# A change to a kernel

A Trainium2 kernel in raw Bass. Each change is traced through the code before it is run; then its result is given, and at the end why.

## The inputs

From the reference program:

~~~python
kernel_name = 'mk_xattn_seq_d1_seqx_r2_03d48e'
~~~

The reference program's inputs, by name, type and shape:

~~~text
x: float32 [4, 1024, 1024]
ctx_2048: float32 [4, 1601, 1024]
mask_Bx1xSxS2_ff0: float32 [4, 1, 1024, 1601]
L0_xattn_Wq: float32 [1024, 1024]
L0_xattn_bq: float32 [1024]
L0_xattn_Wk: float32 [1024, 256]
L0_xattn_bk: float32 [256]
L0_xattn_Wv: float32 [1024, 256]
L0_xattn_bv: float32 [256]
L0_xattn_Wo: float32 [1024, 1024]
L0_xattn_bo: float32 [1024]
L0_xattn_gamma: float32 [1024]
L0_xattn_beta: float32 [1024]
~~~

## The kernel

This version passes the check below. Parts that the changes do not touch are left out, as marked.

~~~python
from contextlib import ExitStack
import numpy as np
import concourse.bass as bass
from concourse import mybir
F32 = mybir.dt.float32
F32R = mybir.dt.float32r
ALU = mybir.AluOpType
ACT = mybir.ActivationFunctionType
P = 128
B, L, H = 4, 1024, 1024
S = 1601
NH, KVH, HD = 32, 8, 32
G = NH // KVH
KV = KVH * HD
KT = H // P
SCALE = float(HD) ** -0.5
EPS = 1e-6
XC = 512
NXC = B * L // XC
NCC = -(-B * S // XC)
LQ = 512
NLQ = B * L // LQ
NSTEP = NLQ * KVH
ST = -(-S // P)
SLAST = S - (ST - 1) * P
STACK = 3 * HD
# ... lines 27 to 37 stand in the diff
    mask_flat = mask.rearrange("b o l s -> (b o l) s")
    out_flat = out.rearrange("b l h -> (b l) h")
    q_dram = nc.dram_tensor("q_parts", [NLQ, KVH, 2, P, LQ], F32, kind="Internal").ap()
    k_dram = nc.dram_tensor("k_parts", [2, KV, B * S], F32, kind="Internal").ap()
    v_dram = nc.dram_tensor("v_rows", [B * S, KV], F32, kind="Internal").ap()
    a_dram = nc.dram_tensor("weighted", [NSTEP, P, LQ], F32, kind="Internal").ap()
    d_dram = nc.dram_tensor("denominators", [NSTEP, G, LQ], F32, kind="Internal").ap()
    r_dram = nc.dram_tensor("reciprocals", [NSTEP, G, LQ], F32, kind="Internal").ap()
    with ExitStack() as whole:
        ident = whole.enter_context(nc.sbuf_tensor("ident", [P, P], F32))
        mask_size = whole.enter_context(nc.sbuf_tensor("mask_size", [P, MT], F32))
        project(nc, x_flat, ctx_flat, mask_flat, wq, bq, wk, bk, wv, bv, q_dram, k_dram, v_dram, ident, mask_size)
        wo_early = whole.enter_context(nc.sbuf_tensor("wo_early", [P, EARLY, H], F32))
        attend(nc, mask_flat, q_dram, k_dram, v_dram, a_dram, d_dram, ident, mask_size, wo, wo_early)
        output(nc, x_flat, wo, wo_early, bo, gamma, beta, a_dram, d_dram, r_dram, out_flat)
def project(nc, x_flat, ctx_flat, mask_flat, wq, bq, wk, bk, wv, bv, q_dram, k_dram, v_dram, ident, mask_size):
    XG, KG = KT, KV // P
    CG = KG + XC // P
    BESIDE = {"x": [(t,) for t in range(KT)], "ctx": [(0, 1), (2, 3), (4,), (5,), (6,), (7,)]}
    HALF = H // 2
# ... lines 58 to 60 left out
    def sums(kind, c):
        return c * CG if kind == "ctx" else c * XG + NCC * CG
# ... lines 63 to 66 left out
    def bank(kind, par, g):
        return ((par * CG if kind == "ctx" else NCC * CG) + g) % 4
    def final(kind, c):
# ... lines 70 to 81 left out
    with ExitStack() as held:
        def sb(name, shape, dt=F32):
            return held.enter_context(nc.sbuf_tensor(name, shape, dt))
        def sem(name):
            return held.enter_context(nc.semaphore(name))
# ... lines 87 to 101 left out
        turned = [held.enter_context(nc.psum_tensor(f"turned{i}", [P, XC], F32)) for i in range(2)]
# ... lines 103 to 114 left out
        turn_done = sem("turn_done")
# ... lines 116 to 123 left out
        mask_in = [sem(f"mask_tile_in{i}") for i in range(2)]
# ... lines 125 to 130 left out
        def _(sp):
            def load(kind, c, half):
                u = chunk(kind, c)
                if not (isinstance(u, int) and u == 0):
                    sp.wait_ge(turn_done, u * KT + (half - 1) * KT // 2)
                src, first = (ctx_flat, start(c)) if kind == "ctx" else (x_flat, c * XC)
                cols = slice(half * HALF, (half + 1) * HALF)
                sp.dma_start(rows[:, :, cols], src[bass.ds(first, XC), cols].rearrange("(t p) h -> p t h", p=P)).then_inc(rows_in[half], 16)
            def load_mask(c, j):
                tile = c * MPC + j
                sp.wait_ge(mask_sized, tile + 1)
                sp.dma_start(landing[:, j % 2 * S:(j % 2 + 1) * S], mask_flat[bass.ds(tile * P, P), :]).then_inc(mask_in[j % 2], 16)
# ... lines 143 to 161 left out
        def _(pe):
            pe.sem_inc(sum_done, 1)
            pe.wait_ge(ident_done, 1)
            def turn(u, t):
# ... lines 166 to 168 left out
                for a in range(XC // P):
                    last = nc.tensor.transpose(turned[t % 2][:, a * P:(a + 1) * P], rows[:, a, t * P:(t + 1) * P], ident[:])
                last.then_inc(turn_done, 1)
            def three(acc, pairs):
                for n, (lhs, rhs) in enumerate(pairs):
                    last = nc.tensor.matmul(acc, lhs, rhs, start=(n == 0), stop=(n == len(pairs) - 1))
                last.then_inc(sum_done, 1)
            def step(kind, c, par):
                u = chunk(kind, c)
                hi, lo = t_hi[par], t_lo[par]
                for g, beside in enumerate(BESIDE[kind]):
# ... lines 180 to 184 left out
                    pe.wait_ge(sum_read, sums(kind, c) + (g + 1))
# ... lines 186 to 208 left out
        def _(act):
# ... lines 210 to 217 left out
            def split_weights_hi(pieces):
                for n in pieces:
                    act.wait_ge(w_in[n % LAND], n // LAND * 16 + 16)
                    nc.scalar.copy(w_pieces[n][1], landed(n)).then_inc(w_hi_done, 1)
            load_weights(range(LAND))
            def split_hi(u, t, par):
                act.wait_ge(turn_done, u * KT + (t + 1))
                nc.scalar.copy(t_hi[par][:, t, :], turned[t % 2][:]).then_inc(hi_done, 1)
# ... lines 226 to 255 left out
        def _(dve):
            dve.sem_inc(lo_done, 2)
            dve.sem_inc(sum_read, 4)
            dve.sem_inc(mask_sized, 2)
            def split_lo(u, t, par):
                dve.wait_ge(hi_done, u * KT + (t + 1))
                nc.vector.tensor_tensor(t_lo[par][:, t, :], turned[t % 2][:], t_hi[par][:, t, :].bitcast(F32), ALU.subtract).then_inc(lo_done, 1)
            def split_weights_lo(pieces):
                for n in pieces:
                    _, hi, lo = w_pieces[n]
# ... lines 266 to 268 left out
            def look_through(c, j):
                dve.wait_ge(mask_in[j % 2], c * (8 * MPC) + (j // 2 + 1) * 16)
                dve.sem_inc(mask_seen, 1)
                nc.vector.tensor_reduce(mask_size[:, bass.ds(c * MPC + j, 1)], landing[:, j % 2 * S:(j % 2 + 1) * S], mybir.AxisListType.X, ALU.max,
                                        apply_absolute_value=True).then_inc(mask_sized, 1)
            def step(kind, c, par):
                u, n0 = chunk(kind, c), sums(kind, c)
                for g, beside in enumerate(BESIDE[kind]):
# ... lines 277 to 291 left out
                    else:
# ... lines 293 to 295 left out
                        nc.vector.tensor_tensor(v_out[j % 2][:], acc[:, 0:KV], bv_row[:], ALU.add).then_inc(sum_read, 1)
# ... lines 297 to 307 left out
        def _(pool):
            nc.gpsimd.memset(ident[:], 0.0).then_inc(ident_zero, 1)
# ... lines 310 to 312 left out
            for i in range(2):
                pool.sem_inc(part_free[i], 1)
                pool.sem_inc(v_free[i], 1)
            def step(kind, c, par):
                p0 = parts(kind, c)
                for g in range(XG if kind == "x" else KG):
                    pool.wait_ge(part_lo, p0 + (g + 1))
                    for n, part in enumerate((o_hi, o_lo)):
                        if kind == "x":
                            dst = q_dram[bass.ds(c, 1), g, n].rearrange("a p l -> (a p) l")
                        else:
                            dst = k_dram[n, g * P:(g + 1) * P, bass.ds(start(c), XC)]
                        pool.dma_start(dst, part[g % 2][:].bitcast(F32)).then_inc(part_stored, 16)
                    pool.wait_ge(part_stored, p0 * 32 + 32 * (g + 1))
                    pool.sem_inc(part_free[g % 2], 1)
                if kind == "ctx":
                    for j in range(XC // P):
                        pool.wait_ge(sum_read, sums(kind, c) + (KG + j + 1 + 4))
                        pool.dma_start(v_dram[bass.ds(start(c) + j * P, P), :], v_out[j % 2][:]).then_inc(v_stored, 16)
                        pool.wait_ge(v_stored, c * (16 * XC // P) + 16 * (j + 1))
                        pool.sem_inc(v_free[j % 2], 1)
            all_chunks(pool, step)
def attend(nc, mask_flat, q_dram, k_dram, v_dram, a_dram, d_dram, ident, mask_size, wo, wo_early):
    QUAD = 4
# ... lines 337 to 364 stand in the diff
    with ExitStack() as held:
        def sb(name, shape, dt=F32):
            return held.enter_context(nc.sbuf_tensor(name, shape, dt))
# ... lines 368 to 392 stand in the diff
        flag_done = sem("flag_done")
        mask_in = [sem(f"mask_in{i}") for i in range(NLT)]
# ... lines 395 to 405 stand in the diff
        lo_copied = sem("shift_lo_copied")
        shift_in = [sem(f"shift_in{i}") for i in range(QB)]
# ... lines 408 to 413 stand in the diff
        denom_copied = sem("denom_copied")
        wo_in = sem("wo_early_in")
        sync_seen = sem("sync_seen")
        mixed_stored = [sem(f"mixed_stored{i}") for i in range(2)]
        denom_stored = [sem(f"denom_stored{i}") for i in range(2)]
        LOGITS0, MIX0, MAX0 = QB * ST * G, QB * ST, 2 * NROW
        block = held.enter_context(nc.Block())
        @block.sync
        def _(sp):
            sp.wait_ge(flag_done, 1)
            any_mask = sp.value_load(flag[0:1, 0:1], min_val=0, max_val=1)
            def load_step(b, lq, n):
                a, j = b * NB + lq, n % QB
                step = a * KVH + n
                sp.wait_ge(logit_done, step * (ST * G) + ST * G)
                sp.sem_inc(sync_seen, 1)
                for r, part in enumerate((0, 1, 0)):
                    src = q_dram[bass.ds(a, 1), n, part].rearrange("a (h d) l -> (a d) h l", d=HD)
                    sp.dma_start(q_sb[j][r * HD:(r + 1) * HD].bitcast(F32), src).then_inc(qk_in[j], 16)
                for r, part in enumerate((0, 0, 1)):
                    src = k_dram[part, n * HD:(n + 1) * HD, bass.ds(b * S, S)]
                    sp.dma_start(k_sb[j][r * HD:(r + 1) * HD, 0:S].bitcast(F32), src).then_inc(qk_in[j], 16)
                sp.wait_ge(mix_done, step * ST + ST)
                sp.sem_inc(sync_seen, 1)
# ... lines 438 to 450 stand in the diff
                    sp.sem_inc(sync_seen, 1)
                    for lt in range(NLT):
                        sp.dma_start(mask_exp[:, lt, :], mask_flat[bass.ds(a * LQ + lt * P, P), :]).then_inc(mask_exp_in, 16)
            def shift(step, j):
                sp.wait_ge(lo_copied, step + 1)
                sp.sem_inc(sync_seen, 1)
                for r in range(2):
                    sp.dma_start(q_sb[j][STACK + r:STACK + r + 1].bitcast(F32).rearrange("a h (t l) -> a (h t) l", l=P),
                                 parts_t[:, r, :].bitcast(F32)).then_inc(shift_in[j], 16)
            def store(step, par):
# ... lines 461 to 466 stand in the diff
            def batch(b, first=False, last=False):
                for lq in range(NB):
                    for n in range(KVH):
                        a = b * NB + lq
                        step = a * KVH + n
                        if n == 0:
                            load_mask_exp(a)
                        ahead = lq * KVH + n + 3
                        if ahead < NB * KVH:
                            load_step(b, ahead // KVH, ahead % KVH)
                        elif not last:
                            load_step(b + 1, 0, ahead % KVH)
                        if not (first and lq == 0 and n == 0):
# ... lines 480 to 501 stand in the diff
            batch(0, first=True)
            with sp.Fori(1, B - 1) as b:
# ... lines 504 to 525 stand in the diff
                    first = weights[buffer(s, POOL[0])]
# ... lines 527 to 651 stand in the diff
                steps(True)
            with pe.Else():
                steps(False)
# ... lines 655 to 694 stand in the diff
                if m == NROW + 3:
                    copy_lo(0)
            quad_steps(0, first=True)
            with dve.Fori(1, NQUAD - 1) as quad:
                quad_steps(quad)
            quad_steps(NQUAD - 1, last=True)
        @block.scalar
        def _(act):
# ... lines 703 to 723 stand in the diff
                nc.scalar.copy(mixed_sb[s % 2][:], mixed[:]).then_inc(mixed_copied, 1)
# ... lines 725 to 743 stand in the diff
                quad_steps(quad)
            quad_steps(NQUAD - 1, last=True)
            copy_mixed(NQUAD - 1, QUAD - 1)
            copy_denominators(NQUAD - 1, QUAD - 1)
def output(nc, x_flat, wo, wo_early, bo, gamma, beta, a_dram, d_dram, r_dram, out_flat):
    NT = OQ // P
    NOB = B * L // OQ
    RING = 2 * NT
    with ExitStack() as held:
        def sb(name, shape, dt=F32):
            return held.enter_context(nc.sbuf_tensor(name, shape, dt))
        def sem(name):
            return held.enter_context(nc.semaphore(name))
        wo_late = sb("wo_late", [P, KVH - EARLY, H])
        wo_hi, wo_lo = sb("wo_hi", [P, KVH, H], F32R), sb("wo_lo", [P, KVH, H], F32R)
        bo_row, gamma_row, beta_row = sb("bo_row", [P, H]), sb("gamma_row", [P, H]), sb("beta_row", [P, H])
        a_in = [sb(f"a_in{i}", [P, KVH, OQ]) for i in range(2)]
        r_in = [sb(f"r_in{i}", [P, KVH, OQ]) for i in range(2)]
        dens = [sb(f"dens{i}", [P, steps * G * LQ // P]) for i, steps in enumerate((KVH, NSTEP - KVH))]
        a_hi = [sb(f"a_hi{i}", [P, KVH, OQ], F32R) for i in range(2)]
        a_lo = [sb(f"a_lo{i}", [P, KVH, OQ], F32R) for i in range(2)]
        total = [sb(f"total{i}", [P, H]) for i in range(RING)]
# ... lines 766 to 769 left out
        acc = [held.enter_context(nc.psum_tensor(f"acc{i}", [P, 2, 512], F32)) for i in range(RING)]
        rows_in = sem("rows_const_in")
        w_in = [sem(f"wo_in{k}") for k in range(EARLY, KVH)]
# ... lines 773 to 781 left out
        total_done = sem("total_done")
# ... lines 783 to 787 left out
        final = sem("final")
# ... lines 789 to 795 left out
        def _(sp):
# ... lines 797 to 805 left out
            def load_weighted(i, j):
                cols = slice(j * OQ, (j + 1) * OQ)
                sp.dma_start(a_in[j][:], a_dram[bass.ds(i * KVH, KVH), :, cols].rearrange("k p l -> p k l")).then_inc(a_landed[j], 16)
            def load_reciprocals(i, j):
                cols = slice(j * OQ, (j + 1) * OQ)
                for h in range(G):
                    sp.dma_start(r_in[j][h * HD:(h + 1) * HD], r_dram[bass.ds(i * KVH, KVH), h, cols].partition_broadcast(HD)).then_inc(a_landed[j], 16)
# ... lines 813 to 816 left out
            def load_x(i, j, first=False):
                for t in range(NT):
                    if not first:
                        sp.wait_ge(stored[j * NT + t], i * 16)
                    sp.dma_start(total[j * NT + t][:], x_flat[rows_of(i, j, t), :]).then_inc(x_landed[j * NT + t], 16)
# ... lines 822 to 838 left out
        def _(pe):
            pe.sem_inc(proj_done, 2 * NT)
            with pe.Fori(0, NOB // 2) as i:
                for j in range(2):
                    pe.wait_ge(a_lo_done, i * 2 + (j + 1))
                    for t in range(NT):
                        pe.wait_ge(total_done, i * RING + (j * NT + t + 1))
                        cols = slice(t * P, (t + 1) * P)
                        for n in range(2):
                            out_cols = slice(n * 512, (n + 1) * 512)
                            for k in range(KVH):
                                if t == 0 and n == 0:
                                    pe.wait_ge(w_lo_done, k + 1)
                                for m, (a, w) in enumerate(((a_hi[j], wo_hi), (a_lo[j], wo_hi), (a_hi[j], wo_lo))):
                                    last = nc.tensor.matmul(acc[j * NT + t][:, n, :], a[:, k, cols], w[:, k, out_cols], start=(k == 0 and m == 0), stop=(k == KVH - 1 and m == 2))
                        last.then_inc(proj_done, 1)
        @block.scalar
        def _(act):
            def split_weights(slices):
                for k in slices:
                    if k >= EARLY:
                        act.wait_ge(w_in[k - EARLY], 16)
                    nc.scalar.copy(wo_hi[:, k, :], raw(k)).then_inc(w_hi_done, 1)
            for k in range(EARLY, KVH):
                act.dma_start(raw(k), wo[k * P:(k + 1) * P, :]).then_inc(w_in[k - EARLY], 16)
            def split_hi(i, j):
                act.wait_ge(normed_done, i * 2 + (j + 1))
                act.wait_ge(proj_done, i * RING + (j * NT + NT))
                nc.scalar.copy(a_hi[j][:], a_in[j][:]).then_inc(a_hi_done, 1)
# ... lines 868 to 883 left out
        def _(dve):
            dve.sem_inc(total_done, RING)
# ... lines 886 to 892 left out
            def normalise(i, j):
                dve.wait_ge(a_landed[j], i * (16 + 16 * G) + (16 + 16 * G))
# ... lines 895 to 898 left out
            def norm(i, j):
                for t in range(NT):
# ... lines 901 to 904 left out
                    nc.vector.tensor_tensor(total[r][:].rearrange("p (c n) -> p c n", c=2), acc[r][:], total[r][:].rearrange("p (c n) -> p c n", c=2), ALU.add).then_inc(total_done, 1)
                    dve.wait_ge(total_done, n + (RING + 1))
                    for c in range(2):
                        nc.vector.bn_stats(stats[r][:, c, :], total[r][:, c * 512:(c + 1) * 512]).then_inc(chain, 1)
# ... lines 909 to 931 left out
        def _(pool):
# ... lines 933 to 970 left out
~~~

## The check

Each version is built for the chip and then run in the instruction-level simulator with its race detector on. The run must end, and the outputs must be finite and agree with the reference within bounds. A version can fail by a data race, a semaphore race, a deadlock, NaN or inf, wrong values, a read of memory that it has not written, or a refusal by the build. The simulator fills memory that was never written with NaN and refuses most reads of bytes that still belong to an earlier tile.

## Change 1, to the kernel above

~~~diff
--- before.py
+++ after.py
@@ -27,11 +27,10 @@
 SHIFT = STACK + 2
 OQ = 256
 MT = B * L // P
-EARLY = 3
+EARLY = 1
 FMAX = 3.0e38
 FAR = 1.0e37
-SPAD = 1604
-HALVES = ((0, 400, 400), (800, 1202, 402))
+HALVES = ((0, 400, 400), (800, S - 402, 402))
 def xattn_program(nc, x, ctx_kv, mask, wq, bq, wk, bk, wv, bv, wo, bo, gamma, beta, out):
     x_flat = x.rearrange("b l h -> (b l) h")
     ctx_flat = ctx_kv.rearrange("b s h -> (b s) h")
@@ -337,28 +336,44 @@
     NQUAD = NSTEP // QUAD
     NROW = G * LQ // P
     LEAD = 6
-    LAG = 2
-    POOL = (0, 1, 3, 4, 6, 7, 8, 9, 10)
-    REST = tuple(st for st in range(ST) if st not in POOL)
+    REST = (2, 5, 8, 11)
+    POOL = tuple(st for st in range(ST) if st not in REST)
     RINGS = (4, 2)
-    SUMS_AT = 2
-    DENSE = [st == SUMS_AT or (st - LAG) % ST in REST for st in range(ST)]
-    TURN_AT = 10
-    PACE = [(1, 1, 0, 1) if DENSE[st] else (1, 0, 0, 1) if st == TURN_AT else (1, int(st == 9), 1, 0) for st in range(ST)]
-    LO_AT = sum(map(sum, PACE[:TURN_AT]))
-    assert sum(map(sum, PACE)) == 2 * NROW
-    assert DENSE[LAG] and DENSE[(ST - 1 + LAG) % ST]
-    MIXED_AT, DENOM_AT = 2, 3
+    BASES = 2
     NPOOL = len(POOL) - 1
+    ORDER = "LMSLSLLMSLSLLMSLLSLMSLLSLLSLMSLLSLMSLLSLLSLMSLLSLMSLLSLLSLMSLLSLPMLSLSLLMSLSLTLSLMLSLLSLLSLMSLSLLLS"
+    FIRST_MIX = 2
+    LO_AT = 25
+    assert [ORDER.count(k) for k in "LSMTP"] == [ST * G, 2 * NROW, ST, 1, 1]
+    BANKS = 3
+    USES = [k for k in ORDER if k in "LTP"]
+    assert len(USES) % BANKS == 0
+    TURN, SUMS = USES.index("T"), USES.index("P")
     QB = 4
     NLT = LQ // P
     NB = L // LQ
+    def exists(step, u):
+        n, k = step * len(USES) + u, USES[u]
+        return n >= 0 and not (k == "P" and step == 0) or k == "T" and step == -1
+    def bank_before(step, u):
+        while True:
+            u -= BANKS
+            if u < 0:
+                step, u = step - 1, u + len(USES)
+            if step < -1:
+                return None
+            if exists(step, u):
+                return step, u
     def ring(st):
-        return (POOL, RINGS[0], 0) if st in POOL else (REST, RINGS[1], RINGS[0])
+        return (POOL, RINGS[0], BASES) if st in POOL else (REST[1:], RINGS[1], BASES + RINGS[0])
     def buffer(s, st):
+        if st == REST[0]:
+            return s % BASES
         tiles, size, first = ring(st)
         return first + (s * len(tiles) + tiles.index(st)) % size
     def tile_before(s, st):
+        if st == REST[0]:
+            return s - BASES, st
         tiles, size, _ = ring(st)
         n = s * len(tiles) + tiles.index(st) - size
         return n // len(tiles), tiles[n % len(tiles)]
@@ -368,25 +383,23 @@
         def sem(name):
             return held.enter_context(nc.semaphore(name))
         q_sb = [sb(f"q_sb{i}", [SHIFT, G, LQ], F32R) for i in range(QB)]
-        k_sb = [sb(f"k_sb{i}", [SHIFT, SPAD], F32R) for i in range(QB)]
+        k_sb = [sb(f"k_sb{i}", [SHIFT, S], F32R) for i in range(QB)]
         v_sb = [sb(f"v_sb{i}", [P, ST, HD]) for i in range(QB)]
-        mask_max = sb("mask_max", [P, NLT, SPAD])
+        mask_max = sb("mask_max", [P, NLT, S])
         mask_exp = sb("mask_exp", [P, NLT, S])
-        masked_row = [sb(f"masked_row{i}", [P, 2 * HALVES[i][2]]) for i in range(2)]
-        half_max = sb("half_max", [P, 2])
+        half_max = [sb(f"half_max{i}", [P, G, NLT, 2]) for i in range(2)]
         row_max = [sb(f"row_max{i}", [P, G, NLT]) for i in range(2)]
         parts_t = sb("parts_t", [NROW, 2, P], F32R)
-        weights = [sb(f"weights{i}", [P, G, LQ]) for i in range(sum(RINGS))]
+        weights = [sb(f"weights{i}", [P, G, LQ]) for i in range(BASES + sum(RINGS))]
         sum_pool = [sb(f"sum_pool{i}", [P, G, LQ]) for i in range(2)]
         ones = sb("ones", [P, HD])
         mixed_sb = [sb(f"mixed_sb{i}", [P, LQ]) for i in range(2)]
         denom_sb = [sb(f"denom_sb{i}", [P, LQ]) for i in range(2)]
-        count = sb("count", [P, 1])
+        count = half_max[0][:, 0, 0, 0:1]
         flag = sb("flag", [1, 1], mybir.dt.int32)
         score = [held.enter_context(nc.psum_tensor(f"score{i}", [P, 2, 512], F32)) for i in range(2)]
-        logit = [held.enter_context(nc.psum_tensor(f"logit{i}", [P, LQ], F32)) for i in range(2)]
+        logit = [held.enter_context(nc.psum_tensor(f"logit{i}", [P, LQ], F32)) for i in range(BANKS)]
         mixed = held.enter_context(nc.psum_tensor("mixed", [P, LQ], F32))
-        denom = held.enter_context(nc.psum_tensor("denom", [P, LQ], F32))
         const_done = sem("const_done")
         count_done = sem("count_done")
         total_done = sem("count_total")
@@ -395,11 +408,12 @@
         mask_ready = [sem(f"mask_ready{i}") for i in range(NLT)]
         mask_exp_in = sem("mask_exp_in")
         mask_exp_seen = sem("mask_exp_seen")
+        mask_max_seen = sem("mask_max_seen")
         mask_exp_ready = sem("mask_exp_ready")
         qk_in = [sem(f"qk_in{i}") for i in range(QB)]
         v_in = [sem(f"v_in{i}") for i in range(QB)]
         score_done = sem("score_done")
-        half_seen = sem("half_seen")
+        row_done = sem("row_max_done")
         max_done = sem("max_done")
         turn_done = sem("maxima_turned")
         hi_copied = sem("shift_hi_copied")
@@ -408,6 +422,9 @@
         logit_done = sem("logit_done")
         exp_done = sem("exp_done")
         pool_added = sem("pool_added")
+        pool_seen = sem("pool_seen")
+        rest_added = sem("rest_added")
+        rest_merged = sem("rest_merged")
         mix_done = sem("mix_done")
         mixed_copied = sem("mixed_copied")
         denom_done = sem("denom_done")
@@ -438,13 +455,12 @@
                 cols = slice(n * HD, (n + 1) * HD)
                 sp.dma_start(v_sb[j][:, 0:ST - 1, :], v_dram[bass.ds(b * S, (ST - 1) * P), cols].rearrange("(t p) d -> p t d", p=P)).then_inc(v_in[j], 16)
                 sp.dma_start(v_sb[j][0:SLAST, ST - 1, :], v_dram[bass.ds(b * S + (ST - 1) * P, SLAST), cols]).then_inc(v_in[j], 16)
-            def load_mask(a, lt):
-                sp.wait_ge(max_done, a * (2 * NROW * KVH) + 2 * G * (lt + 1))
-                sp.sem_inc(sync_seen, 1)
-                sp.dma_start(mask_max[:, lt, 0:S], mask_flat[bass.ds(a * LQ + lt * P, P), :]).then_inc(mask_in[lt], 16)
-            def mask_landed(a, lt):
-                sp.wait_ge(mask_in[lt], a * 16 + 16)
-                sp.sem_inc(mask_ready[lt], KVH // QUAD)
+            def load_mask_max(a):
+                with sp.If(any_mask > 0):
+                    for lt in range(NLT):
+                        sp.wait_ge(max_done, a * (2 * NROW * KVH) + 2 * G * (lt + 1))
+                        sp.sem_inc(sync_seen, 1)
+                        sp.dma_start(mask_max[:, lt, :], mask_flat[bass.ds(a * LQ + lt * P, P), :]).then_inc(mask_in[lt], 16)
             def load_mask_exp(a):
                 with sp.If(any_mask > 0):
                     sp.wait_ge(logit_done, a * (KVH * ST * G) + LOGITS0)
@@ -461,6 +477,7 @@
                 sp.wait_ge(mixed_copied, step + 1)
                 sp.sem_inc(sync_seen, 1)
                 sp.dma_start(a_dram[bass.ds(step, 1)].rearrange("a p l -> (a p) l"), mixed_sb[par][:]).then_inc(mixed_stored[par], 16)
+            def store_sums(step, par):
                 sp.wait_ge(denom_copied, step + 1)
                 sp.sem_inc(sync_seen, 1)
                 sp.dma_start(d_dram[bass.ds(step, 1)].rearrange("a h l -> (a h) l"), denom_sb[par][0:P:HD, :]).then_inc(denom_stored[par], 16)
@@ -480,22 +497,14 @@
                             store(step - 1, (n - 1) % 2)
                         final = last and lq == NB - 1
                         if n == KVH - 2 and not final:
-                            for lt in range(NLT - 1):
-                                load_mask(a + 1, lt)
-                            for lt in range(2):
-                                mask_landed(a + 1, lt)
-                            load_mask(a + 1, NLT - 1)
+                            load_mask_max(a + 1)
+                        if not (first and lq == 0 and n == 0):
+                            store_sums(step - 1, (n - 1) % 2)
                         if not (final and n == KVH - 1):
                             shift(step + 1, (n + 1) % QB)
-                        if n == KVH - 2 and not final:
-                            for lt in range(2, NLT):
-                                mask_landed(a + 1, lt)
             load_step(0, 0, 0)
-            for lt in range(NLT):
-                load_mask(0, lt)
+            load_mask_max(0)
             load_step(0, 0, 1)
-            for lt in range(NLT):
-                mask_landed(0, lt)
             load_step(0, 0, 2)
             shift(0, 0)
             sp.dma_start(wo_early[:], wo[0:EARLY * P].rearrange("(t p) n -> p t n", p=P)).then_inc(wo_in, 16)
@@ -504,22 +513,20 @@
                 batch(b)
             batch(B - 1, last=True)
             store(NSTEP - 1, 1)
+            store_sums(NSTEP - 1, 1)
             for i in range(2):
                 sp.wait_ge(mixed_stored[i], 16 + 16 * (NSTEP // 2))
                 sp.wait_ge(denom_stored[i], 16 + 16 * (NSTEP // 2))
             sp.wait_ge(wo_in, 16)
         @block.gpsimd
         def _(pool):
-            nc.gpsimd.memset(mask_max[:, :, S:SPAD], -FMAX).then_inc(const_done, 1)
-            pool.wait_ge(const_done, 1)
             nc.gpsimd.memset(ones[:], 1.0).then_inc(const_done, 1)
             for i, k in enumerate(k_sb):
-                pool.wait_ge(const_done, 2 + 2 * i)
-                nc.gpsimd.memset(k[0:STACK, S:SPAD].bitcast(F32), 0.0).then_inc(const_done, 1)
-                pool.wait_ge(const_done, 3 + 2 * i)
+                pool.wait_ge(const_done, 1 + i)
                 nc.gpsimd.memset(k[STACK:SHIFT, :].bitcast(F32), 1.0).then_inc(const_done, 1)
             def add(quad, s, n):
                 step, st = quad * QUAD + s, POOL[n + 1]
+                w = min(P, S - st * P)
                 pool.wait_ge(exp_done, quad * (QUAD * ST * G) + (s * ST + st + 1) * G)
                 if n == 0:
                     pool.wait_ge(denom_done, step + 1)
@@ -527,125 +534,172 @@
                 else:
                     pool.wait_ge(pool_added, step * NPOOL + n)
                     first = sum_pool[s % 2]
-                nc.gpsimd.tensor_tensor(sum_pool[s % 2][:], first[:], weights[buffer(s, st)][:], ALU.add).then_inc(pool_added, 1)
+                nc.gpsimd.tensor_tensor(sum_pool[s % 2][0:w], first[0:w], weights[buffer(s, st)][0:w], ALU.add).then_inc(pool_added, 1)
+            def add_rest(quad, s, k):
+                step, st = quad * QUAD + s, REST[k]
+                pool.wait_ge(exp_done, quad * (QUAD * ST * G) + (s * ST + st + 1) * G)
+                if k == 1:
+                    pool.wait_ge(mix_done, quad * (QUAD * ST) + (s * ST + REST[0] + 1 + MIX0))
+                else:
+                    pool.wait_ge(rest_added, step * (16 * (len(REST) - 1)) + 16 * (k - 1))
+                pool.sem_inc(pool_seen, 1)
+                pool.dma_start(weights[buffer(s, REST[0])][:], weights[buffer(s, st)][:], accum_op=ALU.add).then_inc(rest_added, 16)
+            def merge(step, s):
+                pool.wait_ge(pool_added, step * NPOOL + NPOOL)
+                pool.wait_ge(rest_added, step * (16 * (len(REST) - 1)) + 16 * (len(REST) - 1))
+                pool.sem_inc(pool_seen, 1)
+                pool.dma_start(sum_pool[s % 2][:], weights[buffer(s % QUAD, REST[0])][:], accum_op=ALU.add).then_inc(rest_merged, 16)
+            def sums(quad, s, first=False):
+                for n in range(NPOOL):
+                    for k, st in enumerate(REST):
+                        if k and POOL[n] < st < POOL[n + 1]:
+                            add_rest(quad, s, k)
+                    add(quad, s, n)
+                    if n == 0 and not first:
+                        merge(quad * QUAD + (s - 1), s - 1)
             pool.wait_ge(flag_done, 1)
             any_mask = pool.value_load(flag[0:1, 0:1], min_val=0, max_val=1)
-            with pool.Fori(0, NLQ) as a:
+            def clamp_max(a, lts):
+                for lt in lts:
+                    pool.wait_ge(mask_in[lt], a * 16 + 16)
+                    pool.sem_inc(mask_max_seen, 1)
+                    nc.gpsimd.tensor_scalar(mask_max[:, lt, :], mask_max[:, lt, :], -FAR, None, ALU.max).then_inc(mask_ready[lt], KVH // QUAD)
+            def clamp_exp(a):
+                pool.wait_ge(mask_exp_in, a * (16 * NLT) + 16 * NLT)
+                pool.sem_inc(mask_exp_seen, 1)
+                nc.gpsimd.tensor_scalar(mask_exp[:], mask_exp[:], -FAR, None, ALU.max).then_inc(mask_exp_ready, KVH // QUAD)
+            def queries(a, first=False, final=False):
                 with pool.If(any_mask > 0):
-                    pool.wait_ge(mask_exp_in, a * (16 * NLT) + 16 * NLT)
-                    pool.sem_inc(mask_exp_seen, 1)
-                    nc.gpsimd.tensor_scalar(mask_exp[:], mask_exp[:], -FAR, None, ALU.max).then_inc(mask_exp_ready, KVH // QUAD)
-                for q in range(KVH // QUAD):
-                    for s in range(QUAD):
-                        for n in range(NPOOL):
-                            add(a * (KVH // QUAD) + q, s, n)
+                    clamp_exp(a)
+                for n in range(KVH):
+                    if n >= KVH - 2 and not final:
+                        with pool.If(any_mask > 0):
+                            clamp_max(a + 1, range(0, 2) if n == KVH - 2 else range(2, NLT))
+                    sums(a * (KVH // QUAD) + n // QUAD, n % QUAD, first and n == 0)
+            with pool.If(any_mask > 0):
+                clamp_max(0, range(NLT))
+            queries(0, first=True)
+            with pool.Fori(1, NLQ - 1) as a:
+                queries(a)
+            queries(NLQ - 1, final=True)
+            merge(NSTEP - 1, QUAD - 1)
         @block.tensor
         def _(pe):
             pe.sem_inc(logit_done, LOGITS0)
             pe.sem_inc(mix_done, MIX0)
             pe.sem_inc(denom_done, 2)
-            pe.wait_ge(const_done, 2 + 2 * QB)
+            pe.wait_ge(const_done, 1 + QB)
             pe.wait_ge(count_done, 2)
-            nc.tensor.matmul(denom[0:1, 0:1], count[:], ones[:, 0:1], start=True, stop=True).then_inc(total_done, 1)
-            def scores(quad, m, j):
+            nc.tensor.matmul(mixed[0:1, 0:1], count, ones[:, 0:1], start=True, stop=True).then_inc(total_done, 1)
+            def scores(quad, m, j, masked):
                 buf, k = m // NROW % QB, m % NROW
                 lt, h = k // G, k % G
                 if k == 0 and j == 0:
                     pe.wait_ge(qk_in[buf], quad * 96 + 96 * (m // (NROW * QUAD) + 1))
                 if not (isinstance(quad, int) and quad * QUAD * NROW + m == 0):
                     pe.wait_ge(max_done, quad * (2 * QUAD * NROW) + (2 * m + j - 1 + MAX0))
+                if masked and h == 0 and j == 0:
+                    pe.wait_ge(mask_ready[lt], quad + (m // (QUAD * NROW) + 1))
                 s0, s1, w = HALVES[j]
                 for c, start in enumerate((s0, s1)):
-                    last = nc.tensor.matmul(score[j][:, c, 0:w], q_sb[buf][0:STACK, h, lt * P:(lt + 1) * P], k_sb[buf][0:STACK, start:start + w], start=True, stop=True)
+                    last = nc.tensor.matmul(score[j][:, c, 0:w], q_sb[buf][0:STACK, h, lt * P:(lt + 1) * P], k_sb[buf][0:STACK, start:start + w], start=True, stop=not masked, skip_group_check=masked)
+                    if masked:
+                        last = nc.tensor.matmul(score[j][:, c, 0:w], ident[:], mask_max[:, lt, start:start + w], start=False, stop=True, skip_group_check=True)
                 last.then_inc(score_done, 1)
+            def bank_free(quad, s, u):
+                step = quad * QUAD + s
+                before = bank_before(step if isinstance(step, int) else QUAD + s, u)
+                if before is None:
+                    return
+                if not isinstance(step, int):
+                    before = before[0] - QUAD, before[1]
+                    base = quad
+                else:
+                    base = 0
+                bs, bu = before
+                if USES[bu] == "L":
+                    n = bs * (ST * G) + USES[:bu].count("L")
+                    pe.wait_ge(exp_done, base * (QUAD * ST * G) + (n + 1))
+                elif USES[bu] == "T":
+                    pe.wait_ge(lo_copied, base * QUAD + (bs + 2))
+                else:
+                    pe.wait_ge(denom_copied, base * QUAD + bs)
             def turn(quad, s):
                 step = quad * QUAD + s
-                pe.wait_ge(max_done, step * (2 * NROW) + (2 * NROW + MAX0))
+                pe.wait_ge(row_done, step + 1)
                 if not (isinstance(step, int) and step == 0):
-                    pe.wait_ge(exp_done, quad * (QUAD * ST * G) + (((s - 1) * ST + TURN_AT) * G + 3))
-                nc.tensor.transpose(logit[0][0:NROW, 0:P], row_max[s % 2][:].rearrange("p h t -> p (h t)"), ident[:]).then_inc(turn_done, 1)
-            def logits(quad, s, st, h, masked):
-                n = (s * ST + st) * G + h
+                    bank_free(quad, s - 1, TURN)
+                nc.tensor.transpose(logit[TURN % BANKS][0:NROW, 0:P], row_max[s % 2][:].rearrange("p h t -> p (h t)"), ident[:]).then_inc(turn_done, 1)
+            def logits(quad, s, u, masked):
+                n = USES[:u].count("L")
+                st, h = n // G, n % G
                 if st == 0 and h == 0:
                     pe.wait_ge(shift_in[s], quad * 32 + 32)
                     if masked:
                         pe.wait_ge(mask_exp_ready, quad + 1)
-                if not (isinstance(quad, int) and quad == 0 and n < 2):
-                    pe.wait_ge(exp_done, quad * (QUAD * ST * G) + (n - 1))
-                if st == TURN_AT + 1 and h == 0:
-                    step = quad * QUAD + s
-                    pe.wait_ge(lo_copied, NSTEP if isinstance(step, int) and step == NSTEP - 1 else step + 2)
+                bank_free(quad, s, u)
                 w = min(P, S - st * P)
                 keys = slice(st * P, st * P + w)
-                bank = logit[h % 2]
+                bank = logit[u % BANKS]
                 last = nc.tensor.matmul(bank[0:w, :], k_sb[s][:, keys], q_sb[s][:, h, :], start=True, stop=not masked, skip_group_check=masked)
                 if masked:
                     for lt in range(NLT):
                         last = nc.tensor.matmul(bank[0:w, lt * P:(lt + 1) * P], mask_exp[:, lt, keys], ident[:], start=False, stop=(lt == NLT - 1), skip_group_check=True)
                 last.then_inc(logit_done, 1)
-            def sum_heads(out, lhs, rhs, w, start, stop, a=0, b=LQ):
+            def sum_heads(out, lhs, rhs, w, start, stop):
                 for h in range(G):
-                    last = nc.tensor.matmul(out[h * HD:(h + 1) * HD, a:b], lhs, rhs[0:w, h, a:b], start=start, stop=stop, skip_group_check=b - a < LQ)
+                    last = nc.tensor.matmul(out[h * HD:(h + 1) * HD, :], lhs, rhs[0:w, h, :], start=start, stop=stop)
                 return last
-            def mix(quad, tile, a=0, b=LQ):
+            def mix(quad, tile):
                 s, st = tile // ST % QUAD, tile % ST
-                if a == 0:
-                    if st == 0:
-                        pe.wait_ge(v_in[s], quad * 32 + 32)
-                        if not (isinstance(quad, int) and quad * QUAD + s == 0):
-                            pe.wait_ge(mixed_copied, quad * QUAD + s)
-                    pe.wait_ge(exp_done, quad * (QUAD * ST * G) + (tile + 1) * G)
-                w = min(P, S - st * P)
-                last = sum_heads(mixed, v_sb[s][0:w, st, :], weights[buffer(s, st)], w, st == 0, st == ST - 1, a, b)
-                if b == LQ:
-                    last.then_inc(mix_done, 1)
-            def total(quad, tile):
-                s, st = tile // ST % QUAD, tile % ST
-                if st == REST[0] and not (isinstance(quad, int) and quad * QUAD + s == 0):
-                    pe.wait_ge(denom_copied, quad * QUAD + s)
+                if st == 0:
+                    pe.wait_ge(v_in[s], (quad + tile // (QUAD * ST)) * 32 + 32)
+                    if not (isinstance(quad, int) and quad * QUAD + s == 0):
+                        pe.wait_ge(mixed_copied, quad * QUAD + s)
                 pe.wait_ge(exp_done, quad * (QUAD * ST * G) + (tile + 1) * G)
                 w = min(P, S - st * P)
-                sum_heads(denom, ones[0:w, :], weights[buffer(s, st)], w, st == REST[0], False)
-            def denominators(step, par):
-                pe.wait_ge(pool_added, step * NPOOL + NPOOL)
-                sum_heads(denom, ones[:], sum_pool[par], P, False, True).then_inc(denom_done, 1)
+                sum_heads(mixed, v_sb[s][0:w, st, :], weights[buffer(s, st)], w, st == 0, st == ST - 1).then_inc(mix_done, 1)
+            def denominators(step, s):
+                pe.wait_ge(rest_merged, step * 16 + 16)
+                sum_heads(logit[SUMS % BANKS], ones[:], sum_pool[s % 2], P, True, True).then_inc(denom_done, 1)
             def quad_steps(quad, masked, first=False, last=False):
                 for s in range(QUAD):
-                    k = 0
-                    for st in range(ST):
-                        tile = s * ST + st
-                        for h in range(G):
-                            logits(quad, s, st, h, masked)
-                            if h == 1:
-                                if st == SUMS_AT and not (first and s == 0):
-                                    denominators(quad * QUAD + (s - 1), (s - 1) % 2)
-                                if (tile - LAG) % ST in REST and not (first and tile < LAG):
-                                    total(quad, tile - LAG)
-                            if h == 2 and DENSE[st] and not (first and tile < LAG):
-                                mix(quad, tile - LAG)
-                            if h == G - 1 and st == TURN_AT and not (last and s == QUAD - 1):
+                    u = k = 0
+                    tile = s * ST - FIRST_MIX
+                    for work in ORDER:
+                        if work == "L":
+                            logits(quad, s, u, masked)
+                        elif work == "T":
+                            if not (last and s == QUAD - 1):
                                 turn(quad, s + 1)
-                            for _ in range(PACE[st][h]):
-                                m = NROW * (s + 1) + LEAD + k // 2
-                                if not (last and m >= QUAD * NROW):
-                                    scores(quad, m, k % 2)
-                                k += 1
-                            if h % 2 and not DENSE[st] and not (first and tile < LAG):
-                                mix(quad, tile - LAG, h // 2 * LQ // 2, (h // 2 + 1) * LQ // 2)
+                        elif work == "P":
+                            if not (first and s == 0):
+                                bank_free(quad, s, u)
+                                denominators(quad * QUAD + (s - 1), s - 1)
+                        elif work == "M":
+                            if not (first and tile < 0):
+                                mix(quad, tile)
+                            tile += 1
+                        else:
+                            m = NROW * (s + 1) + LEAD + k // 2
+                            if not (last and m >= QUAD * NROW):
+                                scores(quad, m, k % 2, masked)
+                            k += 1
+                        u += work in "LTP"
             def steps(masked):
                 for m in range(NROW + LEAD):
                     for j in range(2):
-                        scores(0, m, j)
+                        scores(0, m, j, masked)
                     if m == NROW + 1:
                         turn(0, 0)
                 quad_steps(0, masked, first=True)
                 with pe.Fori(1, NQUAD - 1) as quad:
                     quad_steps(quad, masked)
                 quad_steps(NQUAD - 1, masked, last=True)
-                for tile in range(QUAD * ST - LAG, QUAD * ST):
-                    total(NQUAD - 1, tile)
+                for tile in range(QUAD * ST - FIRST_MIX, QUAD * ST):
                     mix(NQUAD - 1, tile)
-                denominators(NSTEP - 1, 1)
+                pe.wait_ge(exp_done, NSTEP * ST * G)
+                denominators(NSTEP - 1, QUAD - 1)
             pe.wait_ge(flag_done, 1)
             any_mask = pe.value_load(flag[0:1, 0:1], min_val=0, max_val=1)
             with pe.If(any_mask > 0):
@@ -655,40 +709,33 @@
         @block.vector
         def _(dve):
             dve.sem_inc(max_done, MAX0)
-            nc.vector.tensor_reduce(count[:], mask_size[:], mybir.AxisListType.X, ALU.max).then_inc(count_done, 1)
+            nc.vector.tensor_reduce(count, mask_size[:], mybir.AxisListType.X, ALU.max).then_inc(count_done, 1)
             dve.wait_ge(count_done, 1)
-            nc.vector.tensor_scalar(count[:], count[:], 0.0, None, ALU.not_equal).then_inc(count_done, 1)
+            nc.vector.tensor_scalar(count, count, 0.0, None, ALU.not_equal).then_inc(count_done, 1)
             dve.wait_ge(total_done, 1)
-            nc.vector.tensor_scalar(flag[:], denom[0:1, 0:1], 0.0, None, ALU.not_equal).then_inc(flag_done, 1)
-            dve.wait_ge(const_done, 2 + 2 * QB)
+            nc.vector.tensor_scalar(flag[:], mixed[0:1, 0:1], 0.0, None, ALU.not_equal).then_inc(flag_done, 1)
+            dve.wait_ge(const_done, 1 + QB)
             def maxima(quad, m, j):
                 k = m % NROW
-                lt, h = k // G, k % G
                 n = quad * (2 * QUAD * NROW) + 2 * m
-                if h == 0 and j == 0:
-                    dve.wait_ge(mask_ready[lt], quad + (m // (QUAD * NROW) + 1))
                 dve.wait_ge(score_done, n + (j + 1))
-                if j:
-                    dve.wait_ge(max_done, n + (1 + MAX0))
-                dve.sem_inc(half_seen, 1)
-                s0, _, w = HALVES[j]
-                half, whole = half_max[:, m % 2:m % 2 + 1], row_max[m // NROW % 2][:, h, lt:lt + 1]
-                nc.vector.tensor_tensor_reduce(
-                    masked_row[j][:].rearrange("p (c s) -> p c s", c=2), score[j][:, :, 0:w],
-                    mask_max[:, lt, s0:s0 + 2 * w].rearrange("p (c s) -> p c s", c=2), 1.0,
-                    half if j else -FMAX, ALU.add, ALU.max, whole if j else half).then_inc(max_done, 1)
+                nc.vector.tensor_reduce(half_max[m // NROW % 2][:, k % G, k // G, j:j + 1], score[j][:, :, 0:HALVES[j][2]], mybir.AxisListType.XY, ALU.max).then_inc(max_done, 1)
+                if k == NROW - 1 and j:
+                    step, par = quad * QUAD + m // NROW, m // NROW % 2
+                    dve.wait_ge(max_done, n + (2 + MAX0))
+                    nc.vector.tensor_reduce(row_max[par][:], half_max[par][:], mybir.AxisListType.X, ALU.max).then_inc(row_done, 1)
             def copy_lo(step):
                 dve.wait_ge(hi_copied, step + 1)
-                nc.vector.scalar_tensor_tensor(out=parts_t[:, 1, :], in0=logit[0][0:NROW, 0:P], scalar=-1.0, in1=parts_t[:, 0, :].bitcast(F32),
+                nc.vector.scalar_tensor_tensor(out=parts_t[:, 1, :], in0=logit[TURN % BANKS][0:NROW, 0:P], scalar=-1.0, in1=parts_t[:, 0, :].bitcast(F32),
                                                op0=ALU.mult, op1=ALU.subtract).then_inc(lo_copied, 1)
             def quad_steps(quad, first=False, last=False):
                 for s in range(QUAD):
                     for k in range(2 * NROW):
                         m = NROW * (s + 1) + LEAD + k // 2
+                        if k == LO_AT and not (last and s == QUAD - 1):
+                            copy_lo(quad * QUAD + (s + 1))
                         if not (last and m >= QUAD * NROW):
                             maxima(quad, m, k % 2)
-                        if k == LO_AT and not (last and s == QUAD - 1):
-                            copy_lo(quad * QUAD + (s + 1))
             for m in range(NROW + LEAD):
                 for j in range(2):
                     maxima(0, m, j)
@@ -703,21 +750,27 @@
             for i in range(2):
                 act.sem_inc(mixed_stored[i], 16)
                 act.sem_inc(denom_stored[i], 16)
-            def exponents(quad, s, st, h):
-                n = (s * ST + st) * G + h
+            def exponents(quad, s, u):
+                n = USES[:u].count("L")
+                st, h = n // G, n % G
                 before, old = tile_before(s, st)
                 if h == 0 and not (isinstance(quad, int) and quad == 0 and before < 0):
-                    act.wait_ge(mix_done, quad * (QUAD * ST) + (before * ST + old + 1 + MIX0))
-                    if old in POOL:
-                        act.wait_ge(pool_added, quad * (QUAD * NPOOL) + (before * NPOOL + max(POOL.index(old), 1)))
-                act.wait_ge(logit_done, quad * (QUAD * ST * G) + (n + 1 + LOGITS0))
+                    if st == REST[0]:
+                        act.wait_ge(rest_merged, quad * (16 * QUAD) + (16 * before + 16))
+                    else:
+                        act.wait_ge(mix_done, quad * (QUAD * ST) + (before * ST + old + 1 + MIX0))
+                        if old in POOL:
+                            act.wait_ge(pool_added, quad * (QUAD * NPOOL) + (before * NPOOL + max(POOL.index(old), 1)))
+                        else:
+                            act.wait_ge(rest_added, quad * (QUAD * 16 * (len(REST) - 1)) + 16 * (before * (len(REST) - 1) + REST.index(old)))
+                act.wait_ge(logit_done, quad * (QUAD * ST * G) + ((s * ST + st) * G + h + 1 + LOGITS0))
                 w = min(P, S - st * P)
-                nc.scalar.activation(weights[buffer(s, st)][0:w, h, :], logit[h % 2][0:w, :], ACT.Exp).then_inc(exp_done, 1)
+                nc.scalar.activation(weights[buffer(s, st)][0:w, h, :], logit[u % BANKS][0:w, :], ACT.Exp).then_inc(exp_done, 1)
             def copy_hi(step, before, uses):
                 act.wait_ge(turn_done, step + 1)
                 if before is not None:
                     act.wait_ge(shift_in[before], uses)
-                nc.scalar.mul(parts_t[:, 0, :], logit[0][0:NROW, 0:P], -1.0).then_inc(hi_copied, 1)
+                nc.scalar.mul(parts_t[:, 0, :], logit[TURN % BANKS][0:NROW, 0:P], -1.0).then_inc(hi_copied, 1)
             def copy_mixed(quad, s):
                 act.wait_ge(mix_done, quad * (QUAD * ST) + ((s + 1) * ST + MIX0))
                 act.wait_ge(mixed_stored[s % 2], quad * 32 + (16 * (s // 2) + 16))
@@ -725,19 +778,22 @@
             def copy_denominators(quad, s):
                 act.wait_ge(denom_done, quad * QUAD + (s + 3))
                 act.wait_ge(denom_stored[s % 2], quad * 32 + (16 * (s // 2) + 16))
-                nc.scalar.copy(denom_sb[s % 2][:], denom[:]).then_inc(denom_copied, 1)
+                nc.scalar.copy(denom_sb[s % 2][:], logit[SUMS % BANKS][:]).then_inc(denom_copied, 1)
             def quad_steps(quad, first=False, last=False):
                 for s in range(QUAD):
-                    for st in range(ST):
-                        for h in range(G):
-                            exponents(quad, s, st, h)
-                            if h == 0 and not (first and s == 0):
-                                if st == MIXED_AT:
-                                    copy_mixed(quad, s - 1)
-                                if st == DENOM_AT:
-                                    copy_denominators(quad, s - 1)
-                        if st == TURN_AT and not (last and s == QUAD - 1):
+                    u = mixes = 0
+                    for work in ORDER:
+                        if work == "L":
+                            exponents(quad, s, u)
+                        elif work == "T" and not (last and s == QUAD - 1):
                             copy_hi(quad * QUAD + (s + 1), s, quad * 32 + 32)
+                        elif work == "P" and not (first and s == 0):
+                            copy_denominators(quad, s - 1)
+                        elif work == "M":
+                            mixes += 1
+                            if mixes == FIRST_MIX and not (first and s == 0):
+                                copy_mixed(quad, s - 1)
+                        u += work in "LTP"
             copy_hi(0, None, 0)
             quad_steps(0, first=True)
             with act.Fori(1, NQUAD - 1) as quad:
~~~

### Trace

1. The hunks in order.
- Constants: EARLY 3 to 1; SPAD goes; HALVES becomes (0,400,400), (800,1199,402).
- `attend` tables: REST (2,5,8,11), POOL the other nine tiles, BASES, ORDER, BANKS = 3, `exists`, `bank_before`, `buffer`, `tile_before`.
- Allocations: no `masked_row`, eight `weights`, two `half_max`, `count` a view of `half_max[0]`, three `logit` banks, no `denom`.
- Semaphores: `mask_max_seen`, `row_done`, `pool_seen`, `rest_added`, `rest_merged`.
- SP: `load_mask_max` under an If, `store_sums` split off.
- Pool: memsets reduced, `add_rest` and `merge` as accumulating DMAs, mask clamps.
- PE: mask added by matmul in `scores`, `bank_free`, work driven by ORDER.
- DVE: plain reductions into `half_max`, then `row_max`.
- ACT: banks chosen by u, new waits before `weights` are reused.

2. Does SBUF still fit? Bytes per partition: q_sb 32768, k_sb 4 x 6404 = 25616, v_sb 6656, mask_max 25616, mask_exp 25616, half_max 256, row_max 128, parts_t 1024, weights 65536, sum_pool 16384, ones 128, mixed_sb and denom_sb 8192, flag 4, ident and mask_size 640, wo_early 4096. The sum is 212660. The Trainium skill's SBUF page leaves about 208 KiB after the DMA scratch, so at most a few hundred bytes remain before any rounding. Rounding to 32 bytes adds 172 and fits. The allocator's rounding is not printed; plain sizes fit. In `output`, wo_early plus wo_late is still eight slices.

3. PSUM: two score tensors of two banks, three logit banks and `mixed` make eight. The PSUM page gives eight, so it fits exactly.

4. Is the `count` alias safe? The matmul reads it and increments `total_done`; DVE waits `total_done` before it reads `mixed[0:1, 0:1]` and only afterwards writes `half_max`. PE waits `flag_done` before its steps, so `mixed` is also free. Closed.

5. HALVES: columns 0:400, 400:800, 800:1202 and 1199:1601 cover S; three are read twice, which a maximum tolerates. Dropping the padding memsets matches dropping the padding.

6. ORDER holds 52 L, 32 S, 13 M, one T, one P, as asserted. Cut at each M, the L counts before M1 to M13 are 1, 4, 7, 10, 15, 18, 23, 26, 31, 34, 38, 42, 48. M3 is tile 0 and needs 4 logits (7 issued); M13 is tile 10 and needs 44 (48 issued). No mix precedes its exponents. P comes after 34 L, so SUMS = 34, bank 1. T comes after 40 L and P, so TURN = 41, bank 2. There are 25 S before T, which matches LO_AT = 25. USES has 54 entries, a multiple of 3.

7. Can a `weights` slot be overwritten early? Tile 2 uses slot s % 2, and the exponent two steps later waits `rest_merged`. The ring of four advances 36 per quad and the ring of two advances 12, so both repeat per quad. Tile 11 reuses tile 5's slot and waits `mix_done` and `rest_added` at 16*(before*3+1), which is the first `add_rest`. Closed.

8. Can two accumulating DMAs overlap? `add_rest` with k = 1 waits for the mix of tile 2; k = 2 and 3 wait for the previous count. `merge` waits step*48+48 and the last `pool_added`. The next step's k = 1 is issued at n = 3, after the merge at n = 0 has waited for the earlier counts. The DMA page's warning on accumulate beside another access of the same bytes is met by these waits. `denominators` waits `rest_merged`, and the next use of that `sum_pool` waits `denom_done` at step+1, which with the preset of 2 means step-2 is summed. Closed.

9. Does Pool block PE at P? At P of step s, PE needs the merge of step s-1. Pool issues it after its first add of step s, which needs exponents of tiles 0 and 1 and `denom_done` at step+1, the sums of step s-2 that PE issues at P of step s-1. No cycle.

10. Mask path: SP reloads at n = 6 after the maxima of step 7 have used each lt; Pool clamps lt 0 and 1 at n = 6, lt 2 and 3 at n = 7. PE's first score of the next query block comes at the 21st S of step 6, after step 7's last score at the 20th. Closed.

11. Now `bank_free` through its trips. Step 0, u = 0: `bank_before` gives (-1, 51), not existing, and goes back through bank 0 to no earlier use, returning None. Bank 2, u = 2: it goes back to (-1, 41), a T that exists at step -1, so the wait is `lo_copied` >= 1, met by `copy_lo(0)`. A middle step 9, u = 44: predecessor (9, 41), T, so `lo_copied` >= 11. The T of step 9 turns step 10, and `copy_lo(10)` is the 11th copy. That is right.

12. The last trip: is there a T in step 63? NLQ = 8, KVH = 8, so NSTEP = 64 and NQUAD = 16. PE runs `if not (last and s == QUAD - 1): turn(quad, s + 1)`, so step 63 has no turn; yet `u += work in "LTP"` still counts it. `exists(63, 41)` returns true: `n >= 0 and not (k == "P" and step == 0)`. It excludes no T at the end.

13. At step 63 with u = 44, an L, `bank_before(63, 44)` returns (63, 41). Here quad is the integer 15, so base is 0 and the line `pe.wait_ge(lo_copied, base * QUAD + (bs + 2))` waits for 65.

14. Who can supply 65? Only `copy_lo` increments `lo_copied`. It runs once in the prologue as `copy_lo(0)`, four times in each of quads 0 to 14 (steps 1 to 60), and three times in the last quad (61, 62, 63), since DVE has `if k == LO_AT and not (last and s == QUAD - 1)`. The total is 64. DVE's only preset is `dve.sem_inc(max_done, MAX0)`; the ACT presets are on the stored semaphores.

15. Was this case known to the passing code? The removed wait read `NSTEP if isinstance(step, int) and step == NSTEP - 1 else step + 2`, a cap at 64 for exactly this step. Nothing in `bank_free` replaces the cap. The masked and unmasked branches both call `quad_steps` with `last=True`, so both reach the line.

16. What follows: PE stops before the logits of u = 44 in step 63, ACT waits on `logit_done`, Pool and SP wait on their counts, and `attend` never ends.

17. Weighing: steps 2 to 10 found no certain fault; the space margin of step 2 is thin, and a builder's objection remains possible. The missing 65th increment is certain on every schedule, at the end of attention. The expected result is a hang on PE's `lo_copied` wait.

Verdict before the run: it deadlocks (chance of passing: 3 in 100).

### Result

The version deadlocked.

~~~text
DeadlockException: Deadlock detected!
simulate(): machine quiescent with 42 timeline(s) still parked — deadlock:
  core 0 I-19243: parked on SemWait { wait: SyncWait { sync_type: semaphore, id: 157, ant_name: Some("shift_lo_copied"), wait_mode: sem_ge_imm, wait_value: Some(65), wait_reg: None }, receive_overhead_ns: 29 }
  core 0 I-22635: parked on SemWait { wait: SyncWait { sync_type: semaphore, id: 162, ant_name: Some("logit_done"), wait_mode: sem_ge_imm, wait_value: Some(3527), wait_reg: None }, receive_overhead_ns: 8 }
~~~

## Trying a fix

Steps 12 to 14 of the trace found this fault. `shift_lo_copied` waits for 65, one more than all calls of `copy_lo` supply. The companion wait, `logit_done` at 3527, is 63 * 52 + 42 + 1 + 208: ACT awaits logit 42 of step 63, at u = 44, in bank 2.

~~~diff
--- before.py
+++ after.py
@@ -355,5 +355,5 @@
     def exists(step, u):
         n, k = step * len(USES) + u, USES[u]
-        return n >= 0 and not (k == "P" and step == 0) or k == "T" and step == -1
+        return n >= 0 and not (k == "P" and step == 0) and not (k == "T" and step == NSTEP - 1) or k == "T" and step == -1
     def bank_before(step, u):
         while True:
~~~

With no T in step 63, `bank_before(63, 44)` returns (63, 38), an L with 37 logits before it. PE then waits for `exp_done` at 3276 + 38 = 3314, which ACT reaches before it needs logit 42. The loop's symbolic trips use steps 4 to 7 and stay unchanged, so no earlier wait moves. The remaining risk is a fault behind the hang: the last merge and sums, or left-out lines of `output` that depend on `EARLY`. Chance of passing: 86 in 100.

The patched version passed the check.

The run confirms that the hang is gone and that nothing behind it fails the check; the patched version was not run on a chip. The patch cures the fault: the table now leaves out the turn that step 63 skips. Its new wait on `exp_done` orders the logit after the last read of its bank, so it adds no more order than needed. It gives up no overlap and no part of the change.

## Why change 1 failed

A semaphore wait can be met only if the increments issued in the whole run reach its value. A bank's predecessor must therefore be a use that is really issued. `exists` left out the P that step 0 skips, but not the T that the last step skips.

Before the change, `NSTEP if isinstance(step, int) and step == NSTEP - 1 else step + 2` capped the wait in that step. A chip would hang as well (not run): the Trainium skill's page on debugging hangs lists unsatisfiable semaphore waits as a cause.

The trace in hindsight. The trace's forecast was right. Steps 12 to 14 decided it and hold, and the message confirms step 16's stopping place. On recounting, the 212660 bytes, the ORDER counts, LO_AT 25 and banks 1 and 2 hold.

Step 2 rested on unprinted allocator rounding. The failing version reached the simulator, which settles the open doubts of steps 2 and 17 about space and the build. The patched version passed, so no further fault that the check finds lay behind the hang.

To carry over. When waits are generated from a schedule table, evaluate the predecessor lookup at the first and last steps, where an entry is skipped, and compare each wait value with the total increments; a special case in the removed wait marks where to look.
